# A change to a kernel

A Trainium2 kernel in Tile. Each change is traced through the code before it is run; then its result is given, and at the end why.

## The reference

~~~python
import numpy as np
import jax
import jax.numpy as jnp
def _softmax(x, axis=-1):
    return jax.nn.softmax(x, axis=axis)
def _gelu(x):
    return jax.nn.gelu(x, approximate=True)
def _silu(x):
    return jax.nn.silu(x)
def _sigmoid(x):
    return jax.nn.sigmoid(x)
def _layernorm(x, axis=-1, eps=1e-05):
    m = jnp.mean(x, axis=axis, keepdims=True)
    v = jnp.var(x, axis=axis, keepdims=True)
    return (x - m) / jnp.sqrt(v + eps)
def _scatter_add(tgt, idx, src, axis=0):
    return tgt.at[idx].add(src)
def _segment_sum(src, seg, n):
    return jax.ops.segment_sum(src, seg, n)
kernel_name = 'mk_gnn_ffn_d1_gnn_r32_d85fd0'
def setup_inputs(seed: int=0):
    np.random.seed(seed)
    _w = jnp.asarray
    def _rec_inputs():
        import jax
        import jax.numpy as jnp
        _gk = jax.random.key(seed)
        x = -6.415e-05 + 1 * jax.random.normal(jax.random.fold_in(_gk, 1), (625, 512), jnp.float32)
        _s = jax.random.randint(jax.random.fold_in(_gk, 2), (5000,), 0, 625, jnp.int32)
        _d = jax.random.randint(jax.random.fold_in(_gk, 3), (5000,), 0, 625, jnp.int32)
        _loop = jnp.arange(625, dtype=jnp.int32)
        src = jnp.concatenate([_s, _d, _loop])
        dst = jnp.concatenate([_d, _s, _loop])
        _o = jnp.argsort(dst, stable=True)
        src = src[_o]
        dst = dst[_o]
        edge_type_8 = jax.random.randint(jax.random.fold_in(_gk, 12), (10625,), 0, 8, jnp.int32)
        return (x, src, dst, edge_type_8)
    x, src, dst, edge_type_8 = _rec_inputs()
    def _L0_gnn_setup():
        import jax, jax.numpy as jnp
        import numpy as np
        N = 625
        E = 5000
        D = 512
        R = 8
        key = jax.random.key(seed)
        ks = jax.random.split(key, 8)
        inp = {'input': jax.random.normal(ks[0], (N, D), dtype=jnp.float32), 'heads': jax.random.randint(ks[1], (E,), 0, N), 'tails': jax.random.randint(ks[2], (E,), 0, N), 'rel': jax.random.randint(ks[3], (E,), 0, R), 'W_self': jax.random.normal(ks[4], (D, D), dtype=jnp.float32) * 0.03, 'b_self': jnp.zeros((D,), dtype=jnp.float32), 'W_rel': jax.random.normal(ks[5], (2 * R, D, D), dtype=jnp.float32) * 0.03, 'b_rel': jnp.zeros((2 * R, D), dtype=jnp.float32)}
        return inp
    _L0_gnn_all = _L0_gnn_setup()
    _L0_gnn_in = {k: v for k, v in _L0_gnn_all.items() if k in ('W_self', 'b_self', 'W_rel', 'b_rel')}
    del _L0_gnn_all
    def _L0_ffn_setup():
        import jax, jax.numpy as jnp
        import numpy as np
        B, S, H, E, F, TOP_K = (4, 64, 512, 16, 1024, 2)
        def _moe_forward(inputs, router_w, gate_w, up_w, down_w):
            b, s, h = inputs.shape
            x = inputs.reshape(-1, h)
            T = x.shape[0]
            router_logits = x @ router_w.T
            top_vals, top_idx = jax.lax.top_k(router_logits, TOP_K)
            weights = jax.nn.softmax(top_vals.astype(jnp.float32), axis=-1)
            combine = jnp.zeros((T, router_w.shape[0]), jnp.float32)
            combine = combine.at[jnp.arange(T)[:, None], top_idx].set(weights)
            def step(acc, ew):
                wg, wu, wd, ce = ew
                hid = jax.nn.silu(x @ wg) * (x @ wu)
                y = hid @ wd
                return (acc + ce[:, None] * y, None)
            out0 = jnp.zeros_like(x)
            out, _ = jax.lax.scan(step, out0, (gate_w, up_w, down_w, combine.T))
            return (out.reshape(b, s, h), router_logits, top_idx)
        key = jax.random.key(seed)
        k0, k1, k2, k3, k4 = jax.random.split(key, 5)
        scale = 0.02
        return {'inputs': jax.random.normal(k0, (B, S, H), dtype=jnp.float32), 'router_w': jax.random.normal(k1, (E, H), dtype=jnp.float32) * scale, 'gate_w': jax.random.normal(k2, (E, H, F), dtype=jnp.float32) * scale, 'up_w': jax.random.normal(k3, (E, H, F), dtype=jnp.float32) * scale, 'down_w': jax.random.normal(k4, (E, F, H), dtype=jnp.float32) * scale}
    _L0_ffn_all = _L0_ffn_setup()
    _L0_ffn_in = {k: v for k, v in _L0_ffn_all.items() if k in ('router_w', 'gate_w', 'up_w', 'down_w')}
    del _L0_ffn_all
    return {'x': x, 'src': src, 'dst': dst, 'edge_type_8': edge_type_8, 'L0_gnn_W_self': _L0_gnn_in['W_self'], 'L0_gnn_b_self': _L0_gnn_in['b_self'], 'L0_gnn_W_rel': _L0_gnn_in['W_rel'], 'L0_gnn_b_rel': _L0_gnn_in['b_rel'], 'L0_ffn_router_w': _L0_ffn_in['router_w'], 'L0_ffn_gate_w': _L0_ffn_in['gate_w'], 'L0_ffn_up_w': _L0_ffn_in['up_w'], 'L0_ffn_down_w': _L0_ffn_in['down_w']}
def reference(x, src, dst, edge_type_8, L0_gnn_W_self, L0_gnn_b_self, L0_gnn_W_rel, L0_gnn_b_rel, L0_ffn_router_w, L0_ffn_gate_w, L0_ffn_up_w, L0_ffn_down_w):
    import jax
    import jax.numpy as jnp
    def _L0_gnn_ref(input, heads, tails, rel, W_self, b_self, W_rel, b_rel):
        import jax, jax.numpy as jnp
        import numpy as np
        N = 625
        E = 5000
        D = 512
        R = 8
        h_self = input @ W_self.T + b_self
        H_all = jnp.einsum('rod,nd->rno', W_rel, input) + b_rel[:, None, :]
        msg_to_heads = H_all[rel, tails]
        msg_to_tails = H_all[rel + R, heads]
        agg = jax.ops.segment_sum(msg_to_heads, heads, num_segments=N) + jax.ops.segment_sum(msg_to_tails, tails, num_segments=N)
        return jax.nn.relu(h_self + agg)
    def _L0_ffn_ref(inputs, router_w, gate_w, up_w, down_w):
        import jax, jax.numpy as jnp
        import numpy as np
        B, S, H, E, F, TOP_K = (4, 64, 512, 16, 1024, 2)
        def _moe_forward(inputs, router_w, gate_w, up_w, down_w):
            b, s, h = inputs.shape
            x = inputs.reshape(-1, h)
            T = x.shape[0]
            router_logits = x @ router_w.T
            top_vals, top_idx = jax.lax.top_k(router_logits, TOP_K)
            weights = jax.nn.softmax(top_vals.astype(jnp.float32), axis=-1)
            combine = jnp.zeros((T, router_w.shape[0]), jnp.float32)
            combine = combine.at[jnp.arange(T)[:, None], top_idx].set(weights)
            def step(acc, ew):
                wg, wu, wd, ce = ew
                hid = jax.nn.silu(x @ wg) * (x @ wu)
                y = hid @ wd
                return (acc + ce[:, None] * y, None)
            out0 = jnp.zeros_like(x)
            out, _ = jax.lax.scan(step, out0, (gate_w, up_w, down_w, combine.T))
            return (out.reshape(b, s, h), router_logits, top_idx)
        out, router_logits, selected_experts = _moe_forward(inputs, router_w, gate_w, up_w, down_w)
        return out
    x = x + _L0_gnn_ref(_layernorm(x, axis=-1), src, dst, edge_type_8, L0_gnn_W_self, L0_gnn_b_self, L0_gnn_W_rel, L0_gnn_b_rel)
    x = x + _L0_ffn_ref(_layernorm(x, axis=-1)[None], L0_ffn_router_w, L0_ffn_gate_w, L0_ffn_up_w, L0_ffn_down_w)[0]
    return x
_drawn_inputs = setup_inputs
def setup_inputs(seed=0):
    import zlib
    import numpy as np
    out = dict(_drawn_inputs(seed))
    spreads = {'L0_gnn_b_self': (0.0, 0.334), 'L0_gnn_b_rel': (0.0, 0.1)}
    factors = {'L0_ffn_router_w': 3.696,
     'L0_ffn_gate_w': 3.525,
     'L0_ffn_up_w': 3.447,
     'L0_ffn_down_w': 3.456}
    for name, (base, spread) in spreads.items():
        noise = np.random.default_rng([zlib.crc32(name.encode()), seed]).standard_normal(out[name].shape)
        drawn = base * np.exp(spread * noise) if base else spread * noise
        out[name] = jnp.asarray(drawn.astype(out[name].dtype))
    for name, factor in factors.items():
        out[name] = (out[name] * factor).astype(out[name].dtype)
    return out
~~~

## The kernel

This version passes the check below. Parts that the changes do not touch are left out, as marked.

~~~python
from contextlib import ExitStack, nullcontext
from itertools import chain, islice
import concourse.bass as bass
import concourse.tile as tile
from concourse import mybir
from concourse.bass import ds, ts
from concourse._compat import with_exitstack
F32 = mybir.dt.float32
BF16 = mybir.dt.bfloat16
F16 = mybir.dt.float16
I32 = mybir.dt.int32
U32 = mybir.dt.uint32
# ... lines 13 to 16 left out
P = 128
N = 625
NT = 5
NP = NT * P
E = 10625
EC = 84
EP = EC * P
D = 512
KD = D // P
R = 8
NX = 16
F = 1024
KF = F // P
EPS = 1e-5
STAGES = ((8,), (4, 7, 8))
CAPS = (((18, 18, 18, 18, 16),), ((8, 8, 8, 8, 7), (7, 7, 7, 7, 6), (3, 3, 3, 3, 3)))
NCH = 88
NOSLOT = 120 * P
AHEAD = 20
HP = P // 2
# ... lines 37 to 44 stand in the diff
SG = 6
CG = 4
AWAY = 4096.0
@with_exitstack
def kernel_body(
    ctx: ExitStack,
# ... lines 51 to 63 left out
    out: bass.AP,
):
    nc = tc.nc
    PSUM = bass.MemoryType.PSUM
    dram = ctx.enter_context(tc.tile_pool(name="dram", bufs=1, space=bass.MemoryType.DRAM))
    const = ctx.enter_context(tc.tile_pool(name="const", bufs=1))
# ... lines 70 to 75 stand in the diff
    gnn = ctx.enter_context(ExitStack())
    act = gnn.enter_context(tc.tile_pool(name="act", bufs=1))
    h_tab = [dram.tile([R * NP, D], F32, name=f"h_tab{d}") for d in range(2)]
    hn_rows = dram.tile([NP, D], F32, name="hn_rows")
    xs = act.tile([P, NT, D], F32, name="xs")
# ... lines 81 to 95 left out
    before = const.tile([P, P], BF16, name="before")
    nc.vector.tensor_scalar(before, diff, 0.0, None, op0=ALU.is_gt)
    ones = const.tile([P, P], BF16, name="ones")
# ... lines 99 to 101 left out
    count_f = const.tile([P, P], F32, name="count_f")
# ... lines 103 to 109 left out
    def layernorm(o, xs, tiles, of=None):
# ... lines 111 to 128 left out
        for i, j in enumerate(tiles):
            to, row = o[:, j, :], xs[:, j, :]
            if of:
                to, row = of(to), row.rearrange("p (k q i) -> p k q i", q=NQ, i=Q)
# ... lines 133 to 144 left out
    quarter = ract.tile([P, 1], F32, name="quarter")
# ... lines 146 to 148 left out
    told = ract.tile([P, NT, 2, 5], BF16, name="told")
# ... lines 150 to 155 left out
        token_i[:, NT - 1 :], token_i[:, NT - 1 :], valid, None, op0=ALU.mult
    )
    bits = ract.tile([P, NT], I32, name="bits")
    for q, (what, by) in enumerate(((ALU.logical_shift_right, 3), (ALU.bitwise_and, 7))):
# ... lines 160 to 177 stand in the diff
        wd = pool.tile([P, KF, D], F32, name="wd")
        for t, w in ((wgu[:, :, 0, :], gate_w), (wgu[:, :, 1, :], up_w), (wd, down_w)):
# ... lines 180 to 194 stand in the diff
            load = nc.sync.dma_start(wt, w.rearrange("(k p) o -> p k o", p=P))
            loads.append(load.ins)
            bt = gw.tile([P, D], F32, name="bt")
            nc.sync.dma_start(bt, b[None, :].to_broadcast([P, D]))
            return wt, bt
# ... lines 200 to 206 stand in the diff
                nc.tensor.transpose(pT[:, k, :], xn[:, j, ts(k, P)], ident)
            nc.scalar.copy(xT[:, :, ts(j, P)], pT)
        def linear(wt, j):
            o = pg.tile([P, D], F32, name="o", tag="gu")
            for k in range(KD):
                nc.tensor.matmul(o, xT[:, k, ts(j, P)], wt[:, k, :], start=(k == 0), stop=(k == KD - 1))
# ... lines 213 to 223 left out
        found = [
            (gact.tile([P, NCH], I32, name="rows", tag=f"rows{d}"), gact.tile([P, NCH], F32, name="node", tag=f"node{d}"))
            for d in range(2)
        ]
        def sort(d):
            key, other = (src_i, dst_i) if d == 0 else (dst_i, src_i)
            rows, node = found[d]
# ... lines 231 to 250 left out
            cell = gsort.tile([P, EC], F32, name="cell")
# ... lines 252 to 306 left out
            for g in range(EC // SG):
                cs = ts(g, SG)
                at = gsort.tile([P, SG, P], F16, name="at")
# ... lines 310 to 342 left out
            nc.vector.tensor_scalar(node, got[:, 0, :], 0.0, float(-P), op0=ALU.is_equal, op1=ALU.mult)
            nc.vector.tensor_tensor(node, node, low_i, ALU.add)
        plan = []
        for d in range(2):
            c = 0
            for g, caps in enumerate(CAPS[d]):
# ... lines 349 to 356 stand in the diff
                g = gin.tile([P, D], F32, name="g")
                nc.gpsimd.indirect_dma_start(
# ... lines 359 to 388 stand in the diff
            nc.vector.tensor_tensor(agg[:, ts(j, D)], agg[:, ts(j, D)], m, ALU.add)
        pieces = chain(sort(0), sort(1))
        next(pieces)
        for r in range(R):
            for _ in relation(0, r):
                next(pieces, None)
        for _ in pieces:
            pass
        missed_b = gsort.tile([P, 2], BF16, name="missed_b")
        nc.vector.tensor_copy(missed_b, missed)
        pc = pr.tile([P, 2], F32, name="pc", tag="pT")
        nc.tensor.matmul(pc, ones, missed_b, start=True, stop=True)
# ... lines 401 to 443 stand in the diff
            nc.vector.max(top[:, j, :], lg[:, j, :])
            nc.vector.max_index(idx[:, j, :], top[:, j, :], lg[:, j, :])
            nc.vector.tensor_tensor(
                hot2[:, j],
                (count_f if j < NT - 1 else count_v)[:, None, :NX].to_broadcast([P, 2, NX]),
                idx[:, j, :2, None].to_broadcast([P, 2, NX]),
# ... lines 450 to 455 stand in the diff
        def place_of(j, place):
            own = small.tile([P, 2, NX], F32, name="own")
            nc.vector.tensor_tensor(
                own, hot2[:, j], place[:, j, None, :].to_broadcast([P, 2, NX]), ALU.mult
            )
            own_f = small.tile([P, 2], F32, name="own_f")
            nc.vector.tensor_reduce(own_f, own, AX.X, ALU.add)
# ... lines 463 to 544 stand in the diff
                for k in range(KF):
                    nc.tensor.matmul(y[: n * Q, :], hidT[:, k, :], wd[:, k, :], start=(k == 0), stop=(k == KF - 1))
                rows, width, to = n * Q, D, out
            else:
                for k in range(KF):
                    for h in range(2):
                        nc.tensor.matmul(
                            y[ts(h, HP), : D // 2], hidT[:, k, :], wd[:, k, ts(h, D // 2)],
# ... lines 553 to 564 stand in the diff
            nc.vector.tensor_scalar(row, token, 0.0, AWAY, op0=ALU.is_equal, op1=ALU.mult)
            nc.vector.tensor_tensor(row, row, token, ALU.add)
            nc.vector.tensor_scalar(row, row, -1.0, None, op0=ALU.add)
            return row
        def by_slot(add, row, step, n):
            for g in range(n):
                nc.vector.tensor_copy(
                    add[ts(g, Q), :], row[ts(g, Q), :].rearrange("p (i s) -> p i s", s=step)[:, :, g]
                )
        def summed(who, name):
            n = who.shape[1]
            weight = mact.tile([P, n], F32, name=f"weight{name}")
            nc.vector.tensor_tensor(weight, who[:, :, 0], who[:, :, 1], ALU.add)
            nc.vector.tensor_tensor(weight, weight, who[:, :, 2], ALU.add)
            return weight
        def softmax():
# ... lines 581 to 586 left out
            wt2 = mact.tile([P, NT, 2], F32, name="wt2")
            nc.vector.reciprocal(wt2[:, :, 0], den)
            nc.vector.tensor_tensor(wt2[:, :, 1], ex, wt2[:, :, 0], ALU.mult)
            nc.vector.tensor_scalar(wt2[:, NT - 1], wt2[:, NT - 1], valid, None, op0=ALU.mult)
            nc.vector.tensor_copy(told[:, :, :, 2], wt2)
# ... lines 592 to 602 stand in the diff
        nc.vector.scalar_tensor_tensor(key, place[:, NT, :], float(NX), tie, op0=ALU.mult, op1=ALU.add)
        less = mact.tile([P, NX, NX], F32, name="less")
        nc.vector.tensor_tensor(
            less,
            key[:, None, :].to_broadcast([P, NX, NX]),
            key[:, :, None].to_broadcast([P, NX, NX]),
# ... lines 609 to 613 left out
        nc.vector.tensor_tensor(
# ... lines 615 to 617 left out
            ALU.is_equal,
        )
        nc.vector.tensor_tensor(
            turn, turn, count_f[0:1, None, :NX].to_broadcast([1, NX, NX]), ALU.mult
        )
        whose_f = mact.tile([1, NX], F32, name="whose_f")
# ... lines 624 to 629 stand in the diff
        r3, r4, r5 = RANKS[0], RANKS[0] + RANKS[1], RANKS[0] + RANKS[1] + RANKS[2]
        past = 512.0
        for first, units, a, b in (
# ... lines 633 to 639 stand in the diff
            if a:
                nc.vector.scalar_tensor_tensor(t, rank, float(b), t, op0=ALU.add, op1=ALU.mult)
                nc.vector.tensor_tensor(start, start, t, ALU.add)
            else:
                nc.vector.scalar_tensor_tensor(start, t, float(b), start, op0=ALU.mult, op1=ALU.add)
        nc.vector.tensor_scalar(start, start, float(Q), None, op0=ALU.mult)
        def each(v):
            return v[:, None, :].to_broadcast([P, NT, NX])
        def units_of(place, cap, start):
# ... lines 649 to 666 left out
            for i in range(2):
                nc.vector.tensor_tensor(pick[:, :, i], hot2[:, :, i], slot, ALU.mult)
            slot_f = mact.tile([P, 2 * NT], F32, name="slot_f")
            nc.vector.tensor_reduce(slot_f, pick.rearrange("p j i e -> p (j i) e"), AX.X, ALU.add)
            slot_i = mact.tile([P, 2 * NT], I32, name="slot_i")
            nc.vector.tensor_copy(slot_i, slot_f)
            nc.vector.tensor_scalar(slot_i, slot_i, 5, None, op0=ALU.logical_shift_right)
# ... lines 674 to 679 stand in the diff
            nc.vector.tensor_tensor(
                mine,
                count_f[:, None, :n].to_broadcast([P, 2 * NT, n]),
                unit[:, :, None].to_broadcast([P, 2 * NT, n]),
                ALU.is_equal,
            )
            return mine
        def table(mine, what, pw, name):
            n, m = mine.shape[2], what.shape[3]
            val = mact.tile([P, 2 * NT, n, m], BF16, name=f"val{name}")
            nc.vector.tensor_tensor(
                val,
                mine[:, :, :, None].to_broadcast([P, 2 * NT, n, m]),
                what.rearrange("p j i q -> p (j i) q")[:, :, None, :].to_broadcast([P, 2 * NT, n, m]),
                ALU.mult,
            )
            for c in range(2 * NT):
                mm = nc.tensor.matmul(pw, at[:, c, :], val[:, c], start=(c == 0), stop=(c == 2 * NT - 1))
            return mm.ins
        def rows_to_get(who, name):
# ... lines 700 to 704 left out
            piece = mact.tile([P, n], F32, name=f"piece{name}")
            nc.vector.tensor_scalar(piece, token, float(NQ), quarter, op0=ALU.mult, op1=ALU.add)
            get = mact.tile([P, n], I32, name=f"get{name}")
            nc.vector.tensor_scalar(get, piece, 0.0, None, op0=ALU.max)
# ... lines 709 to 749 stand in the diff
        for n, c, e in ((4, C4, C3), (3, C3, C5 + 3), (2, C5 + 3, NU)):
            adds[n] = mact.tile([P, (e - c) // n], I32, name=f"adds{n}")
            by_slot(adds[n], to_row[:, c:e], n, n)
# ... lines 753 to 769 left out
        rows = []
# ... lines 771 to 774 left out
        for _ in range(ahead):
# ... lines 776 to 778 left out
        for r, c, n in blocks:
            if r != held:
# ... lines 781 to 784 left out
                wgu, wd = load_expert(e)
                held = r
            hidT = hidden(n)
            for g in range(n):
                with tc.issue_after(last_hid):
                    xbT = turned(rows.pop(0))
# ... lines 791 to 793 left out
            if waiting is not None:
                down(*waiting)
            i = (c - first[n]) // n
            waiting = (wd, hidT, n, adds[n][:, i : i + 1])
        down(*waiting)
# ... lines 799 to 814 left out
        def all_again():
            room = wts[0].tile([P, KD, 2, F], F32, name="wgu").rearrange("p k s f -> p (k s f)")
            xs, hn, xT = (room[:, i * NT * D : (i + 1) * NT * D] for i in range(3))
            xs, hn = (t.rearrange("p (j d) -> p j d", j=NT) for t in (xs, hn))
            xT = xT.rearrange("p (k n) -> p k n", k=KD)
            ws = wts[0].tile([P, KF, D], F32, name="wd")
# ... lines 821 to 826 left out
            for j in range(NT):
                pT = pr.tile([P, KD, P], F32, name="pT")
# ... lines 829 to 836 left out
            with tc.For_i(0, EC, 1) as c:
                for d, key, other in ((0, src_i, dst_i), (1, dst_i, src_i)):
# ... lines 839 to 844 left out
                    g = work.tile([P, D], F32, name="ys")
                    nc.gpsimd.indirect_dma_start(
                        out=g, out_offset=None, in_=h_tab[d],
                        in_offset=bass.IndirectOffsetOnAxis(ap=message, axis=0),
                    )
                    for j in range(NT):
                        to = work.tile([P, P], F32, name="xb", bufs=10)
                        nc.vector.tensor_scalar(to, count_f, float(j * P), node, op0=ALU.add, op1=ALU.is_equal)
                        m = py.tile([P, D], F32, name="m", tag="y")
                        nc.tensor.matmul(m, to, g, start=True, stop=True)
                        nc.vector.tensor_tensor(hn[:, j, :], hn[:, j, :], m, ALU.add)
# ... lines 856 to 862 stand in the diff
            none = row("none")
            nc.vector.memset(none, 0.0)
            blocks_past(*units_of(place, none, none))
        with tc.issue_after(last_hid):
            blocks_past(side, ends)
# ... lines 868 to 873 left out
        with loops(n_rest, 1, "0 or 1"):
            with loops(n_again, 1, "0 or 1"):
                all_again()
            with loops(n_more, NOV, "the blocks past each expert's slots, of 2 * 625 pairs") as b:
# ... lines 878 to 881 left out
                wgu, wd = load_expert(e_val)
                pw = py.tile([P, NQ, 5], F32, name="pw", tag="y")
# ... lines 884 to 888 left out
                weight = summed(who[:, :, 2:], "_b")
                add = mact.tile([P, 1], I32, name="add_b")
                by_slot(add, rows_to_add(token, "_b"), NQ, NQ)
                hidT = hidden(NQ)
                for g in range(NQ):
                    o, _ = gate_up(wgu, turned(fetch(get_i[:, g : g + 1])))
                    gated(o, weight[:, g : g + 1], hidT, g)
                down(wd, hidT, NQ, add)
def kernel(x, src, dst, edge_type_8, L0_gnn_W_self, L0_gnn_b_self, L0_gnn_W_rel, L0_gnn_b_rel,
# ... lines 898 to 921 left out
    args = [
        nc.dram_tensor(k, v.shape, mybir.dt.from_np(v.dtype), kind="ExternalInput").ap()
        for k, v in arrays.items()
    ]
    args.append(nc.dram_tensor("out_0", (NP, D), F32, kind="ExternalOutput").ap())
# ... lines 927 to 930 left out
~~~

## The check

Each version is built for the chip and then run in the instruction-level simulator with its race detector on. The run must end, and the outputs must be finite and agree with the reference within bounds. A version can fail by a data race, a semaphore race, a deadlock, NaN or inf, wrong values, a read of memory that it has not written, or a refusal by the build. The simulator fills memory that was never written with NaN and refuses most reads of bytes that still belong to an earlier tile. Tile gives a tile its slot at its first write; tiles of one tag take their slots in the order in which the code first writes them, while other ready work may be reordered; a deadlock over slots is found when the kernel is built. The race detector takes semaphore waits and drains, with what follows from them, as order. Queue order serves between TensorE's matmuls and transposes, except in the row-tile case below; on another engine it does not order a compute instruction's write after an earlier compute instruction's read, whatever the distance. It also counts as data races, when nothing orders them, two engines on one PSUM bank and 32-partition quadrant, reads included; two matmuls from different row tiles of one tiling mode into one bank and quadrant; and two Pool instructions in which different Q7 cores both read or both write the same 16 partitions, the cores being counted from each operand's start partition. A wait on an engine's compute instruction covers its earlier compute instructions. Most reads of SBUF or PSUM bytes last written under another tensor's name are refused, padding included.

## Change 1, to the kernel above

~~~diff
--- before.py
+++ after.py
@@ -37,8 +37,9 @@
 Q = 32
 NQ = P // Q
 HQ = F // NQ
-RANKS = (5, 6, 3, 1)
-ORDER = [14, 0, 11, 1, 12, 2, 13, 3, 5, 6, 7, 4, 8, 9, 10]
+NS, SU, SA = 2, 3, 2
+RANKS = (4, 6, 3, 1)
+ORDER = [13, 0, 10, 1, 11, 2, 12, 4, 5, 3, 6, 7, 8, 9]
 C4, C3, C5, C2 = 0, 4 * RANKS[2], 4 * RANKS[2] + 3 * RANKS[1], 4 * RANKS[2] + 3 * RANKS[1] + 5
 NU = C2 + 2 * RANKS[0]
 NOV = (2 * N) // P + NX
@@ -70,6 +71,7 @@
     small = ctx.enter_context(tc.tile_pool(name="small", bufs=2))
     ract = ctx.enter_context(tc.tile_pool(name="ract", bufs=1))
     wts = [ctx.enter_context(tc.tile_pool(name="wts0", bufs=1))]
+    right = ctx.enter_context(ExitStack())
     pg = ctx.enter_context(tc.tile_pool(name="pg", bufs=4, space=PSUM))
     pr = ctx.enter_context(tc.tile_pool(name="pr", bufs=2, space=PSUM))
     py = ctx.enter_context(tc.tile_pool(name="py", bufs=2, space=PSUM))
@@ -160,18 +162,18 @@
         nc.vector.tensor_scalar(bits, token_i, by, None, op0=what)
         for i in range(2):
             nc.vector.tensor_copy(told[:, :, i, q], bits)
+    step_f = ract.tile([P, SU + 1], F32, name="step_f")
+    nc.vector.tensor_scalar(step_f, count_f[:, : SU + 1], float(Q), None, op0=ALU.mult)
     token_4 = ract.tile([P, NT], F32, name="token_4")
     nc.vector.tensor_scalar(token_4, token_i, float(NQ), None, op0=ALU.mult)
     tie = ract.tile([P, NX], F32, name="tie")
-    nc.vector.tensor_scalar(tie, count_f[:, :NX], 0.0, 65536.0, op0=ALU.is_equal, op1=ALU.mult)
+    nc.vector.tensor_scalar(tie, count_f[:, :NX], float(NS), 65536.0, op0=ALU.is_lt, op1=ALU.mult)
     nc.vector.tensor_tensor(tie, tie, count_f[:, :NX], ALU.add)
-    slot_q = const.tile([P, NQ, NQ, Q], BF16, name="slot_q")
-    nc.vector.tensor_copy(
-        slot_q, count_f.rearrange("p (g t) -> p g t", t=Q)[:, :, None, :].to_broadcast([P, NQ, NQ, Q])
-    )
+    slot_q = const.tile([P, NQ, Q], BF16, name="slot_q")
+    nc.vector.tensor_copy(slot_q, count_f[:, None, :Q].to_broadcast([P, NQ, Q]))
     n_again = const.tile([1, 1], I32, name="n_again")
     early = []
-    def load_expert(e):
+    def load_expert(e, queue=None):
         pool = wts[0]
         wts.append(wts.pop(0))
         wgu = pool.tile([P, KD, 2, F], F32, name="wgu")
@@ -180,15 +182,17 @@
             s = w[e] if isinstance(e, int) else w[ds(e, 1)].rearrange("o k f -> (o k) f")
             behind = tc.issue_after(early.pop(0)) if early else nullcontext()
             with behind:
-                nc.sync.dma_start(t, s.rearrange("(k p) f -> p k f", p=P))
+                (queue or nc.sync).dma_start(t, s.rearrange("(k p) f -> p k f", p=P))
         return wgu, wd
     agg = act.tile([P, NT * D], F32, name="agg")
     with gnn:
-        gw = gnn.enter_context(tc.tile_pool(name="gw", bufs=2))
-        gact = gnn.enter_context(tc.tile_pool(name="gact", bufs=1))
-        gsort = gnn.enter_context(tc.tile_pool(name="gsort", bufs=2))
+        sorting = right.enter_context(ExitStack())
+        gw = sorting.enter_context(tc.tile_pool(name="gw", bufs=2, side="right"))
+        gsort = sorting.enter_context(tc.tile_pool(name="gsort", bufs=2, side="right"))
         goh = gnn.enter_context(tc.tile_pool(name="goh", bufs=3))
-        gin = gnn.enter_context(tc.tile_pool(name="gin", bufs=AHEAD))
+        messages = gnn.enter_context(ExitStack())
+        gact = messages.enter_context(tc.tile_pool(name="gact", bufs=1))
+        gin = messages.enter_context(tc.tile_pool(name="gin", bufs=AHEAD))
         loads = []
         def load_w(w, b):
             wt = gw.tile([P, KD, D], F32, name="wt")
@@ -200,7 +204,7 @@
         ws, bs = load_w(w_self, b_self)
         xn = agg.rearrange("p (j d) -> p j d", j=NT)
         layernorm(xn, xs, range(NT))
-        xT = gact.tile([P, KD, NP], F32, name="xT")
+        xT = gw.tile([P, KD, NP], F32, name="xT", bufs=1)
         for j in range(NT):
             pT = pr.tile([P, KD, P], F32, name="pT")
             for k in range(KD):
@@ -349,8 +353,21 @@
                 for j, cap in enumerate(caps):
                     plan.append((d, STAGES[d][g], c, cap, j))
                     c += cap
-        order = [(d, n, c + i) for d, n, c, cap, _ in plan for i in range(cap)]
-        fetched = []
+        def chunks(p):
+            return [(p[0], p[2] + i) for i in range(p[3])]
+        cell = {(p[0], p[1], p[4]): chunks(p) for p in plan}
+        one, two = STAGES[1][:2]
+        own_cells = [(j, cell[0, R, j]) for j in range(NT)] + [(j, cell[1, one, j]) for j in range(NT - 2)]
+        own_cells.append((0, cell[1, two, 0]))
+        early_of = [[], cell[1, two, 1], cell[1, two, 2]] + [cell[1, one, j] + cell[1, two, j] for j in (3, 4)]
+        late = [cell[1, R, j] for j in range(NT)]
+        relations_of = {(d, c): n for d, n, c0, cap, _ in plan for c in range(c0, c0 + cap)}
+        e3, e4 = early_of[3:]
+        order = [dc for _, cs in own_cells for dc in cs] + early_of[1] + early_of[2] + e3[:2]
+        order += late[0] + e3[2:5] + late[1] + e3[5:10] + late[2] + e3[10:] + late[3] + e4 + late[4]
+        order = [(d, relations_of[d, c], c) for d, c in order]
+        assert len(set(order)) == 2 * NCH
+        fetched = {}
         def gather(count):
             for _ in range(count):
                 d, n, c = order.pop(0)
@@ -359,30 +376,33 @@
                     out=g, out_offset=None, in_=h_tab[d][: n * NP, :],
                     in_offset=bass.IndirectOffsetOnAxis(ap=found[d][0][:, c : c + 1], axis=0),
                 )
-                fetched.append(g)
-        places = {}
-        def collect(cells, pool, tag, done, last=False):
-            for d, _, c0, cap, j in cells:
+                fetched[d, c] = g
+        def collect(cells, pool, tag, done, onto=False):
+            for j, chunks in cells:
                 m = pool.tile([P, D], F32, name="m", tag=tag)
-                if last:
+                if onto:
                     nc.tensor.matmul(m, ident, agg[:, ts(j, D)], start=True, stop=False)
-                for c in range(c0, c0 + cap):
-                    if not fetched:
+                places = []
+                for i, (d, c) in enumerate(chunks):
+                    while (d, c) not in fetched:
                         gather(1)
-                    if (d, c // CG) not in places:
+                    if not places:
+                        n = 1
+                        while n < CG and chunks[i + n : i + n + 1] == [(d, c + n)]:
+                            n += 1
                         to = goh.tile([P, CG, P], F32, name="to")
                         nc.vector.tensor_tensor(
-                            to,
-                            count_f[:, None, :].to_broadcast([P, CG, P]),
-                            found[d][1][:, c // CG * CG : c // CG * CG + CG, None].to_broadcast([P, CG, P]),
+                            to[:, :n],
+                            count_f[:, None, :].to_broadcast([P, n, P]),
+                            found[d][1][:, c : c + n, None].to_broadcast([P, n, P]),
                             ALU.is_equal,
                         )
-                        places[d, c // CG] = to
+                        places = [to[:, k, :] for k in range(n)]
                     nc.tensor.matmul(
-                        m, places[d, c // CG][:, c % CG, :], fetched.pop(0),
-                        start=(c == c0 and not last), stop=(c == c0 + cap - 1),
+                        m, places.pop(0), fetched.pop((d, c)),
+                        start=(i == 0 and not onto), stop=(i == len(chunks) - 1),
                     )
-                    if c == c0 + cap - 1:
+                    if i == len(chunks) - 1:
                         done(j, m)
                     yield
         def added(j, m):
@@ -401,43 +421,50 @@
         again = gsort.tile([1, 1], F32, name="again")
         nc.vector.tensor_reduce(again, pc[0:1, :], AX.X, ALU.max)
         nc.vector.tensor_scalar(n_again, again, 1.0, None, op0=ALU.min)
-        cells = collect(plan[: 3 * NT], py, "y", added)
+        cells = collect(own_cells, py, "y", added)
         def among(relations, n):
             tiles = chain.from_iterable(relation(1, r) for r in relations)
             n_tiles = len(relations) * NT
             for i, _ in enumerate(tiles):
                 for _ in islice(cells, (i + 1) * n // n_tiles - i * n // n_tiles):
                     pass
-        of = [sum(CAPS[0][0]), sum(CAPS[1][0]), sum(CAPS[1][1])]
-        among(range(STAGES[1][0]), of[0] - 8)
-        among(range(STAGES[1][0], STAGES[1][1]), 8 + of[1] - 9)
-        among(range(STAGES[1][1], R), 9 + 20)
+        of = [sum(CAPS[0][0]), sum(CAPS[1][0][:-2]), CAPS[1][1][0]]
+        among(range(one), of[0] - 8)
+        among(range(one, two), 8 + of[1] - 9)
+        among(range(two, R), 9 + of[2])
+        for _ in cells:
+            pass
         early.extend(loads[2:5])
         weights0 = load_expert(0)
-        for _ in cells:
-            pass
+        sorting.close()
+        wts.insert(0, right.enter_context(tc.tile_pool(name="wts1", bufs=1, side="right")))
         hn = agg.rearrange("p (j d) -> p j d", j=NT)
         lg = ract.tile([P, NT, NX], F32, name="lg")
         top = ract.tile([P, NT, 8], F32, name="top")
         idx = ract.tile([P, NT, 8], U32, name="idx")
         hot2 = ract.tile([P, NT, 2, NX], F32, name="hot2")
         mask = ract.tile([P, NT, NX], BF16, name="mask")
-        at0 = ract.tile([P, NT, NQ, P], BF16, name="at0")
-        tok0 = ract.tile([P, NT], F16, name="tok0")
+        mine0 = ract.tile([P, 2 * NT, SU, NS], BF16, name="mine0")
+        tok0 = ract.tile([P, 2 * NT, SU, NS], F16, name="tok0")
+        get0 = ract.tile([P, SU, NS], I32, name="get0")
+        token0 = ract.tile([P, SU, NS], F32, name="token0")
         at = ract.tile([P, 2 * NT, P], BF16, name="at")
-        place = py.tile([P, NT + 1, NX], F32, name="place", tag="y")
+        place = py.tile([P, NT + 2, NX], F32, name="place", tag="y")
+        pw0 = py.tile([P, SU, NS], F32, name="pw0", tag="y")
         def finish(j, m, xs=xs, hn=hn):
             nc.vector.scalar_tensor_tensor(xs[:, j, :], m, 0.0, xs[:, j, :], op0=ALU.max, op1=ALU.add)
             layernorm(hn, xs, [j], parts)
             nc.scalar.dma_start(hn_rows[ts(j, P), :], hn[:, j, :])
             nc.scalar.dma_start(out[ts(j, P), :], xs[:, j, :])
-        def route(j, hn, place, goh):
+        def across(j, hn, goh):
             pT = pr.tile([P, KD, P], F32, name="pT")
             for k in range(KD):
                 nc.tensor.transpose(pT[:, k, :], hn[:, j, ts(k, P)], ident)
             hT = goh.tile([P, KD, P], F32, name="hT", bufs=2)
             nc.scalar.copy(hT, pT)
-            pl = pg.tile([P, NX], F32, name="pl", tag="gu")
+            return hT
+        def route(j, hT):
+            pl = pr.tile([P, NX], F32, name="pl", tag="pT")
             for k in range(KD):
                 nc.tensor.matmul(pl, hT[:, k, :], rw[:, k, :], start=(k == 0), stop=(k == KD - 1))
             nc.vector.tensor_copy(lg[:, j, :], pl)
@@ -450,6 +477,7 @@
                 ALU.is_equal,
             )
             nc.vector.tensor_tensor(mask[:, j], hot2[:, j, 0], hot2[:, j, 1], ALU.add)
+        def placed(j, place):
             for i in range(j):
                 nc.tensor.matmul(place[:, j, :], ones, mask[:, i, :], start=(i == 0), stop=False)
             nc.tensor.matmul(place[:, j, :], before, mask[:, j, :], start=(j == 0), stop=True)
@@ -463,82 +491,87 @@
             own_i = small.tile([P, 2], I32, name="own_i")
             nc.vector.tensor_copy(own_i, own_f)
             nc.vector.tensor_scalar(own_i, own_i, Q - 1, None, op0=ALU.bitwise_and)
-            nc.vector.tensor_copy(own_f, own_i)
+            in_unit = small.tile([P, 2], F32, name="in_unit")
+            nc.vector.tensor_copy(in_unit, own_i)
             nc.vector.tensor_tensor(
                 at[:, 2 * j : 2 * j + 2, :],
-                slot_q[:, 0].rearrange("p q t -> p (q t)")[:, None, :].to_broadcast([P, 2, P]),
-                own_f[:, :, None].to_broadcast([P, 2, P]),
+                slot_q.rearrange("p q t -> p (q t)")[:, None, :].to_broadcast([P, 2, P]),
+                in_unit[:, :, None].to_broadcast([P, 2, P]),
                 ALU.is_equal,
             )
-        def for_first(j):
-            nc.vector.tensor_scalar(
-                at0[:, j], slot_q.rearrange("p g q t -> p g (q t)"), place[:, j, 0:1], None, op0=ALU.is_equal
-            )
-            nc.vector.tensor_tensor(tok0[:, j : j + 1], token_4[:, j : j + 1], mask[:, j, 0:1], ALU.mult)
+            return own_f
+        def fixed(j, own_f):
+            past = small.tile([P, 2, SU + 1], F32, name="past")
+            nc.vector.tensor_tensor(
+                past,
+                own_f[:, :, None].to_broadcast([P, 2, SU + 1]),
+                step_f[:, None, :].to_broadcast([P, 2, SU + 1]),
+                ALU.is_ge,
+            )
+            nc.vector.tensor_tensor(past[:, :, :SU], past[:, :, :SU], past[:, :, 1:], ALU.subtract)
+            pairs = slice(2 * j, 2 * j + 2)
+            nc.vector.tensor_tensor(
+                mine0[:, pairs],
+                past[:, :, :SU, None].to_broadcast([P, 2, SU, NS]),
+                hot2[:, j, :, None, :NS].to_broadcast([P, 2, SU, NS]),
+                ALU.mult,
+            )
+            nc.vector.tensor_scalar(tok0[:, pairs], mine0[:, pairs], token_4[:, j : j + 1], None, op0=ALU.mult)
+        def told_first(j):
+            a = SA if j == NT - 1 else 0
+            for c in (2 * j, 2 * j + 1):
+                nc.tensor.matmul(
+                    pw0[:, a:, :], at[:, c, :], tok0[:, c, a:, :],
+                    start=(c == 0), stop=(c >= 2 * NT - 3),
+                )
+        def get_first(units):
+            nc.vector.tensor_scalar(get0[:, units], pw0[:, units], quarter, 0.0, op0=ALU.add, op1=ALU.max)
+            for s in range(NS):
+                for g in range(SU)[units]:
+                    nc.gpsimd.indirect_dma_start(
+                        out=xb0[:, g, s, :], out_offset=None, in_=hn_quarters,
+                        in_offset=bass.IndirectOffsetOnAxis(ap=get0[:, g, s : s + 1], axis=0),
+                    )
+        def shift_first(place):
+            nc.vector.tensor_tensor(
+                place[:, NT - 1 : NT + 1, :NS], place[:, NT - 1 : NT + 1, :NS],
+                unused[:, None, :].to_broadcast([P, 2, NS]), ALU.subtract,
+            )
         def pairs_of_all(place):
             for i in range(NT):
                 nc.tensor.matmul(place[:, NT, :], ones, mask[:, i, :], start=(i == 0), stop=(i == NT - 1))
-        for j in range(NT + 1):
-            if j < NT:
-                for _ in collect(plan[3 * NT + j : 3 * NT + j + 1], pg, "gu", finish, last=True):
-                    pass
-            if j > 0:
-                route(j - 1, hn, place, goh)
-                for_first(j - 1)
-            if 0 < j < NT:
-                place_of(j - 1, place)
-        pairs_of_all(place)
-        pw0 = pg.tile([P, NQ], F32, name="pw0", tag="gu")
-        for g in range(NQ):
-            for j in range(NT):
-                nc.tensor.matmul(
-                    pw0[:, g : g + 1], at0[:, j, g, :], tok0[:, j : j + 1],
-                    start=(j == 0), stop=(j == NT - 1),
-                )
-        get0 = ract.tile([P, NQ], I32, name="get0")
-        nc.vector.tensor_scalar(get0, pw0, quarter, 0.0, op0=ALU.add, op1=ALU.max)
-        token0 = ract.tile([P, NQ], F32, name="token0")
-        nc.vector.tensor_scalar(token0, pw0, 1.0 / NQ, None, op0=ALU.mult)
-        place_of(NT - 1, place)
-    with ExitStack() as moe:
-        wts.insert(0, moe.enter_context(tc.tile_pool(name="wts1", bufs=1)))
-        wts.insert(1, moe.enter_context(tc.tile_pool(name="wts2", bufs=1)))
-        work = moe.enter_context(tc.tile_pool(name="work", bufs=2))
-        mact = moe.enter_context(tc.tile_pool(name="mact", bufs=1))
-        hn_quarters = hn_rows.rearrange("n (q d) -> (n q) d", q=NQ)
-        def fetch(get):
-            xb = work.tile([P, P], F32, name="xb", bufs=10)
-            nc.gpsimd.indirect_dma_start(
-                out=xb, out_offset=None, in_=hn_quarters,
-                in_offset=bass.IndirectOffsetOnAxis(ap=get, axis=0),
-            )
-            return xb
-        xb0 = [fetch(get0[:, g : g + 1]) for g in range(NQ)]
-        def turned(xb):
-            xbT = work.tile([P, KD, Q], F32, name="xbT", bufs=4)
+        def turned(xb, xbT=None):
+            if xbT is None:
+                xbT = work.tile([P, KD, Q], F32, name="xbT", bufs=4)
             nc.vector.transpose(xbT, xb.rearrange("p (k t) -> p k t", t=Q))
             return xbT
         def gate_up(wgu, xbT):
             o = pg.tile([P, D], F32, name="o", tag="gu")
             for k in range(KD):
-                for c in range(NQ):
-                    last = nc.tensor.matmul(
-                        o[ts(c, Q), :].rearrange("p (s m i) -> p s m i", s=2, i=Q),
-                        xbT[:, k, :],
-                        wgu[:, k].rearrange("p s (m c i) -> p s m c i", c=NQ, i=Q)[:, :, :, c, :],
-                        start=(k == 0), stop=(k == KD - 1),
-                    )
-            return o, last.ins
+                last = gate_up_of(k, o, wgu, xbT)
+            return o, last
+        def gate_up_of(k, o, wgu, xbT):
+            for c in range(NQ):
+                last = nc.tensor.matmul(
+                    o[ts(c, Q), :].rearrange("p (s m i) -> p s m i", s=2, i=Q),
+                    xbT[:, k, :],
+                    wgu[:, k].rearrange("p s (m c i) -> p s m c i", c=NQ, i=Q)[:, :, :, c, :],
+                    start=(k == 0), stop=(k == KD - 1),
+                )
+            return last.ins
         def gated(o, weight, hidT, g):
             sil = work.tile([P, HQ], F32, name="sil")
             nc.scalar.activation(sil, o[:, :HQ], AF.Silu)
             hid = work.tile([P, HQ], F32, name="hid")
-            nc.vector.scalar_tensor_tensor(hid, sil, weight, o[:, HQ:], op0=ALU.mult, op1=ALU.mult)
+            if weight is None:
+                nc.vector.tensor_tensor(hid, sil, o[:, HQ:], ALU.mult)
+            else:
+                nc.vector.scalar_tensor_tensor(hid, sil, weight, o[:, HQ:], op0=ALU.mult, op1=ALU.mult)
             return nc.vector.transpose(hidT[:, :, ts(g, Q)], hid.rearrange("p (m t) -> p m t", t=Q)).ins
         def hidden(n):
             t = work.tile([P, KF, P], F32, name="hidT", bufs=3)
             return t if n == NQ else t.rearrange("p k t -> p (k t)")[:, : KF * n * Q].rearrange("p (k t) -> p k t", k=KF)
-        def down(wd, hidT, n, add):
+        def down(wd, hidT, n, add, weight=None):
             y = py.tile([P, D], F32, name="y")
             ys = work.tile([P, D], F32, name="ys")
             if n > 2:
@@ -553,12 +586,97 @@
                             start=(k == 0), stop=(k == KF - 1),
                         )
                 rows, width, to = P, D // 2, out.rearrange("n (h d) -> (n h) d", h=2)
-            nc.scalar.copy(ys[:rows, :width], y[:rows, :width])
+            if weight is None:
+                nc.scalar.copy(ys[:rows, :width], y[:rows, :width])
+            else:
+                nc.scalar.mul(ys[:rows, :width], y[:rows, :width], weight[:rows])
             nc.gpsimd.indirect_dma_start(
                 out=to, in_=ys[:rows, :width], in_offset=None,
                 out_offset=bass.IndirectOffsetOnAxis(ap=add[:rows], axis=0),
                 bounds_check=NP * D // width - 1, oob_is_err=False, compute_op=ALU.add,
             )
+        hn_quarters = hn_rows.rearrange("n (q d) -> (n q) d", q=NQ)
+        xb0 = ract.tile([P, SU, NS, P], F32, name="xb0")
+        unused = ract.tile([P, NS], F32, name="unused")
+        adding = [collect([(j, early_of[j] + late[j])], pg, "gu", finish, onto=True) for j in range(NT)]
+        def add(j, n):
+            for _ in islice(adding[j], n):
+                pass
+        def rest(j):
+            hT = across(j, hn, goh)
+            yield
+            route(j, hT)
+            yield
+            placed(j, place)
+            yield
+            fixed(j, place_of(j, place))
+            told_first(j)
+            yield
+        tiles = [rest(j) for j in range(NT)]
+        add(1, 7)
+        add(2, 7)
+        add(0, 3)
+        add(3, 2)
+        weights = [weights0, load_expert(1, nc.scalar)]
+        add(3, 3)
+        for j, of in enumerate(((3, 3), (3, 3), (4, 4))):
+            next(tiles[j])
+            add(j + 1, 3)
+            next(tiles[j])
+            add(of[0], 3)
+            next(tiles[j])
+            add(of[1], (2, 1, 1)[j])
+            next(tiles[j])
+        for n in (2, 2, 1):
+            next(tiles[3])
+            add(4, n)
+        next(tiles[3])
+        get_first(slice(0, SA))
+        def begun(e, g, xbT=None):
+            o = pg.tile([P, D], F32, name="o", tag="gu")
+            return o, weights[e][0], turned(xb0[:, g, e, :], xbT)
+        xbT0 = ract.tile([P, 2, KD, Q], F32, name="xbT0")
+        add(4, 6)
+        o00, o01 = (begun(0, g, xbT0[:, g]) for g in range(2))
+        add(4, 1)
+        messages.close()
+        work = right.enter_context(tc.tile_pool(name="work", bufs=2, side="right"))
+        mact = right.enter_context(tc.tile_pool(name="mact", bufs=1, side="right"))
+        for i in range(NT - 1):
+            nc.tensor.matmul(place[:, NT + 1, :NS], ones, mask[:, i, :NS], start=(i == 0), stop=(i == NT - 2))
+        nc.vector.tensor_scalar(
+            unused, place[:, NT + 1, :NS], float(SA * Q), float(SA * Q), op0=ALU.min, op1=ALU.subtract
+        )
+        hidT0 = [hidden(SU) for _ in range(NS)]
+        def steps(ks, o):
+            for k in ks:
+                last = gate_up_of(k, *o)
+            return last
+        steps(range(KD), o00)
+        next(tiles[4])
+    with ExitStack() as moe:
+        wts.insert(0, moe.enter_context(tc.tile_pool(name="wts2", bufs=1)))
+        steps((0, 1), o01)
+        gated(o00[0], None, hidT0[0], 0)
+        next(tiles[4])
+        steps((2, 3), o01)
+        o10, o11 = begun(1, 0), begun(1, 1)
+        next(tiles[4])
+        pairs_of_all(place)
+        shift_first(place)
+        steps((0, 1), o10)
+        next(tiles[4])
+        get_first(slice(SA, SU))
+        steps((2, 3), o10)
+        steps(range(KD), o11)
+        gated(o01[0], None, hidT0[0], 1)
+        def fetch(get):
+            xb = work.tile([P, P], F32, name="xb", bufs=10)
+            nc.gpsimd.indirect_dma_start(
+                out=xb, out_offset=None, in_=hn_quarters,
+                in_offset=bass.IndirectOffsetOnAxis(ap=get, axis=0),
+            )
+            return xb
         def rows_to_add(token, name):
             n = token.shape[1]
             row = mact.tile([P, n], F32, name=f"row{name}")
@@ -592,11 +710,6 @@
             nc.vector.tensor_tensor(wt2, wt2, told[:, :, :, 2], ALU.subtract)
             nc.vector.tensor_copy(told[:, :, :, 3], wt2)
             nc.vector.tensor_tensor(told[:, :, :, 4], wt2, told[:, :, :, 3], ALU.subtract)
-        wgu, wd = weights0
-        o0 = []
-        for g in range(NQ - 1):
-            o0.append(gate_up(wgu, turned(xb0[g])))
-        hidT0 = hidden(NQ)
         def row(name):
             return mact.tile([P, NX], F32, name=name)
         key = row("key")
@@ -624,6 +737,7 @@
         nc.vector.tensor_reduce(whose_f, turn, AX.X, ALU.add)
         whose = mact.tile([1, NX], I32, name="whose")
         nc.vector.tensor_copy(whose, whose_f)
+        gated(o10[0], None, hidT0[1], 0)
         cap, start, t = row("cap"), row("start"), row("t")
         nc.vector.tensor_scalar(start, rank, 2.0, float(C2), op0=ALU.mult, op1=ALU.add)
         nc.vector.memset(cap, 2.0 * Q)
@@ -633,7 +747,7 @@
             (r3, 1, 1.0, C3 - 3 * r3 - C2),
             (r4, 1, 1.0, C4 - 4 * r4 - C3 + 3 * r3),
             (r5, 1, 0.0, C5 - C4 - 4 * (r5 - r4)),
-            (NX - 1, -1, 0.0, past),
+            (NX - NS, SU - 5, 0.0, past),
         ):
             nc.vector.tensor_scalar(t, rank, float(first), None, op0=ALU.is_ge)
             nc.vector.scalar_tensor_tensor(cap, t, float(units * Q), cap, op0=ALU.mult, op1=ALU.add)
@@ -674,6 +788,10 @@
             side = mact.tile([P, 2 * NT], F32, name="side")
             nc.vector.tensor_copy(side, slot_i)
             return side, ends
+        gated(o11[0], None, hidT0[1], 1)
+        o02, o12 = begun(0, 2), begun(1, 2)
+        steps(range(KD), o02)
+        last = steps(range(KD), o12)
         side, ends = units_of(place, cap, start)
         def of_units(unit, n, name):
             mine = mact.tile([P, 2 * NT, n], BF16, name=f"mine{name}")
@@ -709,41 +827,33 @@
             return token, get
         mine = of_units(side, NU, "")
         pw = py.tile([P, NU, 2], F32, name="pw", tag="y")
-        with tc.issue_after(o0[1][1]):
-            made = table(mine, told[:, :, :, :2], pw, "_t")
-        with tc.issue_after(made):
-            o0.append(gate_up(wgu, turned(xb0[NQ - 1])))
+        with tc.issue_after(last):
+            table(mine, told[:, :, :, :2], pw, "_t")
         who = mact.tile([P, NU, 2], F32, name="who")
         nc.vector.tensor_copy(who, pw)
         token, get_i = rows_to_get(who, "")
         softmax()
-        val0 = mact.tile([P, NT, 2, 3], BF16, name="val0")
-        nc.vector.tensor_tensor(
-            val0, told[:, :, :, 2:], hot2[:, :, :, 0:1].to_broadcast([P, NT, 2, 3]), ALU.mult
-        )
-        nc.vector.tensor_tensor(val0[:, :, 0, :], val0[:, :, 0, :], val0[:, :, 1, :], ALU.add)
-        pv0 = pr.tile([P, NQ, 3], F32, name="pv0", tag="pT")
-        with tc.issue_after(o0[-1][1]):
-            for g in range(NQ):
-                for j in range(NT):
-                    nc.tensor.matmul(
-                        pv0[:, g, :], at0[:, j, g, :], val0[:, j, 0, :],
-                        start=(j == 0), stop=(j == NT - 1),
-                    )
-        who0 = mact.tile([P, NQ, 3], F32, name="who0")
+        gated(o02[0], None, hidT0[0], 2)
+        last_hid = gated(o12[0], None, hidT0[1], 2)
+        pv0 = pr.tile([P, SU * NS, 3], F32, name="pv0", tag="pT")
+        table(mine0.rearrange("p c g s -> p c (g s)"), told[:, :, :, 2:], pv0, "_0")
+        who0 = mact.tile([P, SU * NS, 3], F32, name="who0")
         nc.vector.tensor_copy(who0, pv0)
-        weight0 = summed(who0, 0)
-        for g in range(NQ):
-            last_hid = gated(o0[g][0], weight0[:, g : g + 1], hidT0, g)
+        nc.vector.tensor_scalar(token0, pw0, 1.0 / NQ, None, op0=ALU.mult)
+        weight0 = summed(who0, "_0").rearrange("p (g s) -> p g s", s=NS)
+        row0 = rows_to_add(token0.rearrange("p g s -> p (g s)"), "_0").rearrange("p (g s) -> p g s", s=NS)
+        add0 = mact.tile([P, NS], I32, name="add0")
+        by0 = mact.tile([P, NS], F32, name="by0")
+        for g in range(SU):
+            nc.vector.tensor_copy(add0[ts(g, Q), :], row0[ts(g, Q), g, :])
+            nc.vector.tensor_copy(by0[ts(g, Q), :], weight0[ts(g, Q), g, :])
         pw_w = pr.tile([P, NU, 3], F32, name="pw_w", tag="pT")
-        with tc.issue_after(o0[-1][1]):
-            table(mine, told[:, :, :, 2:], pw_w, "_w")
+        table(mine, told[:, :, :, 2:], pw_w, "_w")
         who_w = mact.tile([P, NU, 3], F32, name="who_w")
         nc.vector.tensor_copy(who_w, pw_w)
         weight = summed(who_w, "")
-        add0 = mact.tile([P, 1], I32, name="add0")
-        by_slot(add0, rows_to_add(token0, 0), NQ, NQ)
-        down(wd, hidT0, NQ, add0)
+        for e in range(NS):
+            down(weights[e][1], hidT0[e], SU, add0[:, e : e + 1], by0[:, e : e + 1])
         to_row = rows_to_add(token, "")
         nc.vector.tensor_scalar(to_row[:, C5 + 3 :], to_row[:, C5 + 3 :], 2.0, half, op0=ALU.mult, op1=ALU.add)
         adds = {}
@@ -856,7 +966,8 @@
             place = py.tile([P, NT + 1, NX], F32, name="place", tag="y")
             for j in range(NT):
                 finish(j, hn[:, j, :], xs, hn)
-                route(j, hn, place, work)
+                route(j, across(j, hn, work))
+                placed(j, place)
                 place_of(j, place)
             pairs_of_all(place)
             softmax()
~~~

### Trace

1. Hunks in order.
- Constants: `NS, SU, SA = 2, 3, 2`; RANKS sums to 14, ORDER has 14 entries; C3 = 12, C5 = 30, C2 = 35, NU = 43.
- New `right` stack; `step_f` [P,4]; `tie` marks experts below NS; `slot_q` [P,4,32]; `load_expert` takes a queue.
- `gw`, `gsort` on the right side, `xT` into `gw`; `gact`, `gin` under `messages`.
- New gather `order`, `fetched` as a dict, `collect` over chunk lists.
- `wts1` opens after `sorting.close()`; `place` [P,7,16] and `pw0` [P,3,2], both tag "y".
- `route` split into `across`, `route` (`pl` on tag "pT"), `placed`; new `fixed`, `told_first`, `get_first`, `shift_first`.
- `down` takes `weight`; new interleaved schedule, `xb0`, `xbT0`, `unused`; `wts2`.
- Rank table, `pv0`, `token0`, `add0`, `by0`; `all_again` follows the split.

2. Chunk counts. `own_cells` holds 88 + 24 + 7 = 119; `among` takes 80 + 23 + 16 = 119. `order` adds 7 + 7 + 15 (e3) + 13 (e4) + 15 (late) = 57, total 176 = 2·NCH. The assert holds.

3. `adding`. Lengths are 3, 10, 10, 18, 16. Tile 1: 7 + 3. Tile 2: 7 + 3. Tile 3: 2 + 3, then 3 + 2, 3 + 1, then 3 = 17? Trip j=0 gives 3 + 2, j=1 gives 3 + 1, j=2 gives `add(3, 3)`: 5 + 5 + 4 + 3 = 17 of 18. Recount of e3: `cell[1, one, 3]` has cap 8, `cell[1, two, 3]` cap 7, so e3 = 15, plus late 3 = 18. The e3 slices in `order` run `[:2]`, `[2:5]`, `[5:10]`, `[10:]`, that is 2, 3, 5, 5.

4. Recheck of trip j=1: `of = (3, 3)`; `add(2, 3)`, `add(of[0], 3)` gives tile 3 three chunks, `add(of[1], (2, 1, 1)[1])` gives one. Before it tile 3 stands at 2 + 3 + 3 + 2 = 10, after it at 14. Trip j=2: `add(j + 1, 3)` gives 17; the other two go to tile 4. The later calls are `add(4, n)`, `add(4, 6)`, `add(4, 1)`: tile 4 gets 3 + 1 + 5 + 6 + 1 = 16, complete. Tile 3 stays at 17 of 18 if the lengths are right.

5. Is the length of e3 right? The key is `cell[p[0], p[1], p[4]]` with `p[1] = STAGES[d][g]`; `one, two = 4, 7`. `CAPS[1][0] = (8, 8, 8, 8, 7)`: j=3 gives 8, j=4 gives 7. `CAPS[1][1] = (7, 7, 7, 7, 6)`: j=3 gives 7, j=4 gives 6. `CAPS[1][2]` is 3 throughout. So e3 = 15, e4 = 13; the total of 176 in step 2 needs exactly these. Tile 3 has 18 chunks.

6. How many yields does `collect` make? The `if onto` matmul carries no yield. Each chunk yields once, and `if i == len(chunks) - 1: done(j, m)` comes before that chunk's yield. `islice(adding[j], n)` draws exactly n items. Tile 0 (3 chunks, `add(0, 3)`) and tiles 1, 2, 4 thus reach `finish`. Tile 3 stops after i = 16, so i = 17 never runs: its last matmul with `stop=True` and `finish(3, m)` are never emitted before `next(tiles[3])`, and no later printed line draws from `adding[3]`.

7. Does the gathering disturb this? `gather(1)` runs only while the wanted chunk is absent. The last chunk of `late[3]` is gathered when tile 4 asks for e4[0] (order: `late[3] + e4`) and stays in `fetched`, never read. Its tile in "g" has a write and no reader, so its release depends on that write alone. The lookahead peak elsewhere is a few tiles against `AHEAD = 20`; no slot cycle here.

8. Can the build still give slots on "gu" (4)? m1, m2, m0, m3 take four; m0 finishes at once. m4 is first written in trip j=2, when m1 and m2 are done. m3 has matmul writes and no reader; the tile is released after its last accessor, the 17th chunk. o00, o01 follow with m4 live; o10 is written after `gated(o00)`; o11 makes o01, o10, o11; o02 and o12 come after the `gated` calls of o01, o10, o11. At most four live. `pl` and `pT` alternate in two slots. Tag "y": `place` and `pw0` hold both slots until `units_of` reads `place`; `pw` takes that slot; `token0` reads `pw0` before `down` writes `y`. A later `blocks_past(side, ends)` takes no `place`. No deadlock is visible.

9. What does tile 3 then hold? `across(3, hn, goh)` transposes `hn[:, 3]`, which is `agg[:, ts(3, D)]`: written earlier by `layernorm(xn, ...)` and `added`, under the name `agg`. The read is legal and finite, but it is the raw partial sum, not the second layernorm. Routing for tokens 384 to 511 comes from wrong logits, finite ones.

10. `finish` is the printed writer of `hn_rows[ts(j, P), :]` and `out[ts(j, P), :]`. Without `finish(3)` rows 384 to 511 of `hn_rows` are never written on the main path, and those of `out` only by the scatter adds of `down` (`all_again` runs only if `n_again` is 1). `get_first(slice(0, SA))` follows `next(tiles[3])` and gathers from `hn_quarters` at `get0 = pw0 + quarter`. Experts 0 and 1 draw about 78 pairs each over 625 tokens; tiles 0 to 2 fill about 48 places, so tile 3's tokens fall in places up to 63, units 0 and 1, unless the wrong logits avoid both experts for all 128 tokens. Some token index above 384 is then gathered from `hn_rows`, a DRAM tile never written there. The ranked experts' `fetch` reads those rows in any case, since every tile 3 token picks two experts.

11. What does that read give? The memory was never written, so the simulator supplies NaN; no earlier tile owned these DRAM bytes. The NaN rows go to `xb0`, through `nc.vector.transpose` into `xbT0`, the gate and up matmuls, Silu, `down`, and the accumulating scatter adds onto `out` rows that were never written either. Whether the indirect gather itself is refused, the Trainium skill does not say.

12. Remaining places. `told_first`: `start=(c == 0)` clears the bank once; c = 7 stops, `get_first` reads units 0 to 1, and on the chip c = 8, 9 then add to unit 2 with bits still set. `place[:, NT + 1, :NS]` starts a group after the groups for tiles 0 to 3 ended, clearing bits only. `shift_first`: `unused` = min(n, 64) − 64 moves tile 4's places to 64 and above, and totals likewise; `placed(4)` is complete before it. `down` with n = 3 uses 96 rows, all written in `add0`, `by0`. The pool sizes on the two sides cannot be summed; those lines are left out.

13. Weighing. The count 17 against 18 is fixed by the Python trace and holds on every schedule: `finish(3)` is missing, so 128 rows of `hn_rows` stay unwritten and those of `out` miss its store. The first visible effect is the gather of unwritten DRAM rows, which the NaN fill turns into NaN in `xb0` and then in the output; a refusal of that read as unwritten memory ranks second, a build complaint about the unread tile third. The forecast is a failure by NaN.

Verdict before the run: it produces NaN or inf (chance of passing: 4 in 100).

### Result

The version produced NaN or inf.

~~~text
NonfiniteError: hn_rows_83 has 9728 nan elements, 59.375% of the runs that the gather moves
~~~

## Why change 1 failed

Another version passed the same check. Against the failing version (the hunks that bear on the fault; 3 others are left out):

~~~diff
--- before.py
+++ after.py
@@ -363,8 +363,8 @@
         late = [cell[1, R, j] for j in range(NT)]
         relations_of = {(d, c): n for d, n, c0, cap, _ in plan for c in range(c0, c0 + cap)}
         e3, e4 = early_of[3:]
-        order = [dc for _, cs in own_cells for dc in cs] + early_of[1] + early_of[2] + e3[:2]
-        order += late[0] + e3[2:5] + late[1] + e3[5:10] + late[2] + e3[10:] + late[3] + e4 + late[4]
+        order = [dc for _, cs in own_cells for dc in cs] + early_of[1] + early_of[2] + e3[:3]
+        order += late[0] + e3[3:6] + late[1] + e3[6:11] + late[2] + e3[11:] + late[3] + e4 + late[4]
         order = [(d, relations_of[d, c], c) for d, c in order]
         assert len(set(order)) == 2 * NCH
         fetched = {}
@@ -610,13 +608,16 @@
             placed(j, place)
             yield
             fixed(j, place_of(j, place))
-            told_first(j)
+            if j < NT - 1:
+                told_first(slice(0, SA), (2 * j, 2 * j + 2), 2 * NT - 2)
+            else:
+                told_first(slice(SA, SU), (2 * j, 2 * j + 2), 2 * NT)
             yield
         tiles = [rest(j) for j in range(NT)]
         add(1, 7)
         add(2, 7)
         add(0, 3)
-        add(3, 2)
+        add(3, 3)
         weights = [weights0, load_expert(1, nc.scalar)]
         add(3, 3)
         for j, of in enumerate(((3, 3), (3, 3), (4, 4))):
~~~

The message reports NaN in `hn_rows` in the runs that a gather moves. Tile 3 has 8 + 7 + 3 = 18 chunks (`early_of[3] + late[3]`), but the schedule draws 2 + 3 + 3 + 2 + 3 + 1 + 3 = 17. By the code, `done(j, m)` runs only at `i == len(chunks) - 1`, so `finish(3, m)` is never emitted and rows 384 to 511 of `hn_rows` and `out` get no store from it.

One of the four gathers of `get_first(slice(0, SA))`, the first reads of `hn_rows`, is likely the one named: 9728 elements are 76 of its 128 runs of 128 (59.375%), or 19 rows with 4 quarters each. With tokens counted from 1 (`rows_to_add` subtracts 1), an empty place gives `max(quarter, 0)`, a row of tile 0, so the 19 likely are tile 3 tokens. Those tokens were routed from wrong logits, since `across(3, ...)` read the unnormalised partial sum in `agg`.

The repair of the missing `finish(3, m)` is `add(3, 3)` in place of `add(3, 2)`: 18 draws. The shifted `e3` slices only match the gather order to it. The `told_first` calls differ as well; their new definition is not printed, and they do not change the number of draws from `adding[3]`. Before the change a plain `for _ in collect(...)` loop ran every tile to its end. A chip would be harmed too: outside `all_again` the printed code never stores those 128 rows of `hn_rows`, and reaches those of `out` only with the scatter adds of `down`.

The trace in hindsight. The forecast was right. Steps 4 and 6 decided it: 17 draws against 18 chunks, so `finish(3, m)` is never emitted; step 10 followed it to the gather. The message settles the doubt of step 11: the gather of unwritten DRAM was reported as NaN, at the gather itself, before any matmul read those rows. Steps 7 and 8 hold, since the build gave a program despite the unread gather tile and the unread accumulator of tile 3. The estimate of 48 places in step 10 was a guess from even routing, and "the printed writer" rested on left-out lines holding no other store.

To carry over. When a loop that drains a generator is replaced by hand-counted `islice` draws, sum the draws per generator and compare with its number of yields; a shortfall of one silently drops the closing step and the stores in it.
